# A change to a kernel

A Trainium2 kernel in raw Bass. Each change is traced through the code before it is run; then its result is given, and at the end why.

## The inputs

The reference program's inputs, by name, type and shape:

~~~text
L0_attn_x: float32 [4, 1024, 256]
L0_attn_in_proj_w: float32 [2176, 256]
L0_attn_conv_w: float32 [1024, 1, 4]
L0_attn_conv_b: float32 [1024]
L0_attn_A_param: float32 [16, 64, 64]
L0_attn_ln_w: float32 [1024]
L0_attn_ln_b: float32 [1024]
L0_attn_out_proj_w: float32 [256, 1024]
L0_ffn_router_weight: float32 [16, 256]
L0_ffn_e_bias: float32 [16]
L0_ffn_gate_w: float32 [16, 128, 256]
L0_ffn_up_w: float32 [16, 128, 256]
L0_ffn_down_w: float32 [16, 256, 128]
L0_ffn_sh_gate_w: float32 [256, 256]
L0_ffn_sh_up_w: float32 [256, 256]
L0_ffn_sh_down_w: float32 [256, 256]
~~~

## The kernel

This version passes the check below. Parts that the changes do not touch are left out, as marked.

~~~python
from contextlib import ExitStack
import concourse.bass as bass
from concourse import mybir
P = 128
D = 256
KT = D // P
TOK = 4096
TILE = 512
SUB = TILE // P
NT = TOK // TILE
E = 16
SH = 2
NU = SH + E
GROUPS = 4
EPG = E // GROUPS
NB = TOK // P
GT = (2, 4, 2)
NG = len(GT)
TILE0 = [sum(GT[0:g]) for g in range(NG)]
GB = [SUB * n for n in GT]
GMAX = max(GB)
NP = NB // 2
PAIR0 = [2 * t for t in TILE0]
RP = [(4 * n + E) // 4 * 2 for n in GB]
XG_OF = (0, 1, 0)
XQ = 4
YO = 4
GBUF = 4
PIECES_W = [(0, SH), (SH, SH + 6), (SH + 6, SH + 11), (SH + 11, NU)]
NORMALIZE_AT = {("both", 4): 3, ("both", 6): 4, ("both", 7): 5, ("shared", 8): 6, ("shared", 9): 7}
LATE = (2, 3, 10, 11)
PER = 6
WORDS = [(2 * n + PER - 1) // PER for n in RP]
LOGITS = ((0, 0), (1, 0), (0, 2 * P))
ROUND = 8388608.0
SENTINEL = -3.0e38
TAKEN = -2.0e38
LN_EPS = 1e-5
DI = 1024
CT = DI // P
NST = 64
HALF = P // 2
TAPS = 4
BATCH = 4
PAIRS = DI // 2
COL_Z, COL_BC, COL_CB = DI, 2 * DI, 2 * DI + P
NCOL = 2 * DI + 2 * P
MAX_RATE = 1.25
F32 = mybir.dt.float32
F32R = mybir.dt.float32r
U32 = mybir.dt.uint32
I32 = mybir.dt.int32
ALU = mybir.AluOpType
ACT = mybir.ActivationFunctionType
AX = mybir.AxisListType
def pairs_of_tiles(eng, body):
    for par in range(2):
        body(par, par)
    with eng.Fori(1, NT // 2 - 1) as i:
        for par in range(2):
            body(i * 2 + par, par)
    for par in range(2):
        body(NT - 2 + par, par)
def more(t, ahead):
    return not isinstance(t, int) or t + ahead < NT
def combine_at(g, b):
    return (12 if g == 0 else 4) + 8 * b // 5
def ffn_events():
    for r in range(0, 4):
        yield "route", r
    for r in range(4, 8):
        yield "both", r
    for r in range(8, 12):
        yield "route", r
    for r in (8, 9, 0, 1):
        yield "shared", r
    for r in range(12, 16):
        yield "route", r
    for g in range(NG):
        for i in range(RP[g]):
            yield "routed", (g, i)
    for r in (2, 3, 12, 13, 14, 15, 10, 11):
        yield "shared", r
UNITS_OF = {"route": 0, "both": SH, "shared": SH, "routed": 1}
EVENTS = list(ffn_events())
OUTPUTS = [(kind, n) for kind, n in EVENTS if kind != "route"]
def ffn_block(nc, ctx, whole, consts, label, src, dst, scratch, w, shared_sems, nth):
    ident, upper, ones_m = consts["ident"], consts["upper"], consts["ones"]
    def sb(name, shape, dt=F32):
        return ctx.enter_context(nc.sbuf_tensor(f"{label}_{name}", shape, dt))
    def psum(name, shape):
        return ctx.enter_context(nc.psum_tensor(f"{label}_{name}", shape, F32))
    def sem(name):
        if name not in shared_sems:
            shared_sems[name] = whole.enter_context(nc.semaphore(f"ffn_{name}"))
        return shared_sems[name]
    def sems(name, n):
        return [sem(f"{name}{i}") for i in range(n)]
    xT_ps = psum("xT_ps", [P, 2, TILE])
    gu_ps = psum("gu_ps", [P, 2, TILE])
    hT_ps = psum("hT_ps", [P, 2, TILE])
    y_ps = psum("y_ps", [P, 2, TILE])
    wgu = sb("wgu", [P, NU, KT, 2 * P])
    wd = sb("wd", [P, NU, D])
    wr = sb("wr", [P, KT, E])
    xn = sb("xn", [P, NB, D])
    xin = sb("xin", [P, NT, SUB, D])
    xq = sb("xq", [P, XQ, SUB, D])
    gbuf = sb("gbuf", [P, GBUF, 4, D])
    yo = sb("yo", [P, YO, TILE])
    xT = sb("xT", [P, 2, TILE])
    sg = sb("sg", [P, 2, 2 * P])
    h = sb("h", [P, 2, 2 * P])
    hT = sb("hT", [P, 4, 2 * P])
    blank = gbuf[:, 0]
    bias = sb("bias", [P, E])
    later = sb("later", [P, GROUPS])
    half_neg = sb("half_neg", [P, SUB])
    bn = sb("bn", [P, SUB, 6])
    mv = sb("mv", [P, NT, SUB, 2])
    var = sb("var", [P, NT, SUB])
    rstd = sb("rstd", [P, NT, SUB])
    nbias = sb("nbias", [P, NT, SUB])
    score_of = [sb("score0", [P, GMAX * E]), sb("score1", [P, GMAX * E])]
    sc_of = sb("sc", [P, GMAX * E])
    pmax_of = sb("pmax", [P, GMAX * GROUPS * 2])
    pmin_of = sb("pmin", [P, GMAX * GROUPS * 2])
    top1_of = sb("top1", [P, GMAX * GROUPS])
    mid1_of = sb("mid1", [P, GMAX * GROUPS])
    mid2_of = sb("mid2", [P, GMAX * GROUPS])
    gsum_of = sb("gsum", [P, GMAX * GROUPS])
    grank_of = sb("grank", [P, GMAX * GROUPS])
    beats_of = sb("beats", [P, GMAX * GROUPS])
    gmask_of = sb("gmask", [P, GMAX * GROUPS], U32)
    seek_of = sb("seek", [P, GMAX * (E + 4)])
    found_of = sb("found", [P, GMAX * (E + 4)])
    top8_of = sb("top8", [P, GMAX * 8])
    mask_of = sb("mask", [P, GMAX * E])
    wt_of = sb("wt", [P, GMAX * E])
    tsum_of = sb("tsum", [P, GMAX])
    counts_of = sb("counts", [P, 2 * GMAX * E])
    tot_of = sb("tot", [P, GMAX * E])
    run_of = sb("run", [P, GMAX * E])
    s8_of = sb("s8", [P, GMAX * 8])
    si_of = sb("si", [P, 3 * GMAX * 4], I32)
    tiles = sb("tiles", [P, 4, E])
    seg = [sb(f"seg{g}", [P, E, GB[g]]) for g in range(NG)]
    rows = [sb(f"rows{g}", [P, GB[g], 4], U32) for g in range(NG)]
    w4 = [sb(f"w4_{g}", [P, GB[g], 4]) for g in range(NG)]
    e_of = sb("e_of", [P, 1])
    words = [sb(f"words{g}", [1, WORDS[g]], I32) for g in range(NG)]
    small_in = sem("small_in")
    w_in = sems("w_in", len(PIECES_W))
    init_done = sem("init_done")
    filled = sems("filled", 2)
    x_in = sems("x_in", NT)
    q_in = sems("q_in", XQ)
    var_ready = sem("var_ready")
    rstd_ready = sem("rstd_ready")
    nbias_ready = sem("nbias_ready")
    xn_ready = sem("xn_ready")
    xT_in_psum = sem("xT_in_psum")
    xT_ready = sem("xT_ready")
    logits_in_psum = sem("logits_in_psum")
    score_ready = sem("score_ready")
    mask_ready = sem("mask_ready")
    counts_in_psum = sem("counts_in_psum")
    counts_copied = sem("counts_copied")
    rows_ready = sem("rows_ready")
    weights_ready = sem("weights_ready")
    e_ready = sem("e_ready")
    words_in_psum = sem("words_in_psum")
    words_ready = sem("words_ready")
    scattered = sems("scattered", NG)
    gu_ready = sem("gu_ready")
    silu_done = sem("silu_done")
    h_ready = sem("h_ready")
    hT_in_psum = sem("hT_in_psum")
    hT_done = sems("hT_done", 2)
    y_in_psum = sem("y_in_psum")
    part_out = sem("part_out")
    y_out = sem("y_out")
    yo_stored = sems("yo_stored", YO)
    gathered = sems("gathered", GBUF)
    combined = sem("combined")
    stored = sem("stored")
    chain = sem("chain")
    xg = [scratch["xg"][XG_OF[g]] for g in range(NG)]
    yg = scratch["yg"]
    src_v = src.rearrange("(t p s) d -> t p s d", p=P, s=SUB)
    dst_v = dst.rearrange("(t p s) d -> t p s d", p=P, s=SUB)
    xg_v = [a.rearrange("(q p s) d -> q p s d", p=P, s=SUB) for a in xg]
    yg_v = [a.rearrange("(q p s) d -> q p s d", p=P, s=SUB) for a in yg]
    at_event = {e: k for k, e in enumerate(EVENTS)}
    FINAL = [("shared", r) for r in (2, 3, 12, 13, 14, 15, 10, 11)]
    LAST = [(1, 13), (1, 14), (1, 15)] + [(2, b) for b in range(GB[2])]
    EARLY = [(g, combine_at(g, SUB * (t - TILE0[g]) + SUB - 1) + 3, t) for g in range(2)
             for t in range(TILE0[g], TILE0[g + 1]) if 2 * t + 1 not in LATE]
    EARLY = {(g + 1, i): t for g, i, t in EARLY if i < RP[g + 1]}
    AT_END = [t for t in (4, 1, 6, 5, 7) if t not in EARLY.values()]
    ROUTES = [(k, n) for k, (kind, n) in enumerate(EVENTS) if kind in ("route", "both")]
    COUNT_AT = [("both", 4), ("shared", 0), ("routed", (0, 5))]
    PACK_AT = [("both", 6), ("routed", (0, 1)), ("routed", (0, 9))]
    fresh = nth == 0
    def group_of_pair(r):
        return max(g for g in range(NG) if PAIR0[g] <= r)
    def routed_before(g):
        return sum(RP[0:g])
    def quad_no(g, q):
        return routed_before(g) // 2 + q
    def outputs_before(kinds, yy):
        return sum(kind in kinds for kind, _ in OUTPUTS[0:yy])
    def unit_table():
        j = yy = 0
        table = []
        for k, (kind, n) in enumerate(EVENTS):
            for u in range(UNITS_OF[kind]):
                table.append((kind, n, u, yy))
                j += 1
            yy += kind != "route"
        return table
    UNITS = unit_table()
    def routed_units(j):
        return sum(kind == "routed" for kind, _, _, _ in UNITS[0:j])
    def done_at(j):
        if j < 2:
            return None
        kind, n, u, yy = UNITS[j - 2]
        return (kind, n, yy) if u == UNITS_OF[kind] - 1 else None
    block = ctx.enter_context(nc.Block())
    @block.sync
    def _(sp):
        def load_weights(piece):
            a, b = PIECES_W[piece]
            sp.dma_start(wgu[:, a:b].rearrange("p n k c -> p n (k c)"), w["gate_up"][:, a:b, :]).then_inc(w_in[piece], 16)
            sp.dma_start(wd[:, a:b, :], w["down"][:, a:b, :]).then_inc(w_in[piece], 16)
        def fill(g):
            for q in range(RP[g] // 2):
                sp.dma_start(xg_v[g][q], blank).then_inc(filled[g], 16)
        def load_quad(g, q):
            load = quad_no(g, q)
            if q == 0:
                sp.wait_ge(scattered[g], 16 * 4 * GB[g] * (nth + 1))
            if load >= XQ:
                old = load - XQ
                og = max(i for i in range(NG) if quad_no(i, 0) <= old)
                sp.wait_ge(xT_in_psum, at_event["routed", (og, 2 * (old - quad_no(og, 0)) + 1)] + 1)
            sp.dma_start(xq[:, load % XQ], xg_v[g][q]).then_inc(q_in[load % XQ], 16)
        def store_y(g, i):
            n = routed_before(g) + i
            sp.wait_ge(y_out, n + 1)
            sp.dma_start(yg_v[g][i // 2][:, 2 * (i % 2):2 * (i % 2) + 2, :],
                         yo[:, n % YO, :].rearrange("p (s d) -> p s d", s=2)).then_inc(yo_stored[n % YO], 16)
        def store_tile(t):
            sp.wait_ge(combined, SUB * (t + 1))
            if 2 * t + 1 in LATE:
                sp.wait_ge(part_out, outputs_before(("both", "shared"), [m for _, m in OUTPUTS].index(2 * t + 1)) + 1)
            sp.dma_start(dst_v[t], xin[:, t]).then_inc(stored, 16)
        sp.dma_start(wr[:], w["router"]).then_inc(small_in, 16)
        sp.dma_start(bias[:], w["e_bias"].partition_broadcast(P)).then_inc(small_in, 16)
        for t in range(NT):
            sp.dma_start(xin[:, t], src_v[t]).then_inc(x_in[t], 16)
        load_weights(0)
        if fresh:
            sp.wait_ge(init_done, 2 + NG)
            fill(0)
        for piece in range(1, len(PIECES_W)):
            load_weights(piece)
        if fresh:
            fill(1)
        for q in range(XQ):
            load_quad(0, q)
        for g in range(2):
            for i in range(RP[g]):
                store_y(g, i)
                if i % 2 == 0:
                    if XQ + i // 2 < RP[g] // 2:
                        load_quad(g, XQ + i // 2)
                    else:
                        load_quad(g + 1, XQ + i // 2 - RP[g] // 2)
                if (g, i) in EARLY:
                    store_tile(EARLY[g, i])
        for i in range(RP[2]):
            store_y(2, i)
            if i % 2 == 0 and XQ + i // 2 < RP[2] // 2:
                load_quad(2, XQ + i // 2)
            if (2, i) in EARLY:
                store_tile(EARLY[2, i])
        for t in AT_END:
            store_tile(t)
        sp.wait_ge(stored, 16 * NT)
    @block.gpsimd
    def _(pool):
        G = nc.gpsimd
        pool.wait_ge(consts["ready"], consts["count"])
        G.memset(half_neg[:], -0.5).then_inc(init_done, 1)
        for g in range(NG):
            G.memset(seg[g][:], 1.0).then_inc(init_done, 1)
        pool.wait_ge(init_done, 1 + NG)
        if fresh:
            G.memset(blank, 0.0).then_inc(init_done, 1)
        for g in range(NG):
            G.memset(seg[g][:, :, 0:1], 0.0).then_inc(init_done, 1)
        pool.wait_ge(init_done, 1 + 2 * NG + fresh)
        def rstd_of(t):
            pool.wait_ge(var_ready, t + 1)
            G.tensor_tensor(rstd[:, t], var[:, t], half_neg[:], ALU.pow).then_inc(rstd_ready, 1)
        def scatter(g, b):
            for k in range(4):
                G.indirect_dma_start(xg[g], bass.IndirectOffsetOnAxis(ap=rows[g][:, b, k:k + 1], axis=0),
                                     xn[:, SUB * TILE0[g] + b, :], None, bounds_check=2 * RP[g] * P - 1,
                                     oob_is_err=False).then_inc(scattered[g], 16)
        def scatter_group(g):
            pool.wait_ge(rows_ready, g + 1)
            if fresh and g < 2:
                pool.wait_ge(filled[g], 16 * (RP[g] // 2))
            if XG_OF[g] != g:
                pool.wait_ge(xT_in_psum, at_event["routed", (XG_OF[g], RP[XG_OF[g]] - 1)] + 1)
            for b in range(GB[g]):
                scatter(g, b)
                if g == 0 and b in (1, 2):
                    rstd_of(5 + b)
        def gather_group(g):
            upto = routed_before(g + 1)
            for s in range(YO):
                pool.wait_ge(yo_stored[s], 16 * len(range(s, upto, YO)))
            for b in range(GB[g]):
                n = SUB * TILE0[g] + b
                if n >= GBUF:
                    pool.wait_ge(combined, n - GBUF + 1)
                for k in range(4):
                    G.indirect_dma_start(gbuf[:, n % GBUF, k, :], None, yg[g],
                                         bass.IndirectOffsetOnAxis(ap=rows[g][:, b, k:k + 1], axis=0),
                                         bounds_check=2 * RP[g] * P - 1,
                                         oob_is_err=False).then_inc(gathered[n % GBUF], 16)
        for t in range(6):
            rstd_of(t)
        scatter_group(0)
        scatter_group(1)
        scatter_group(2)
        gather_group(0)
        gather_group(1)
        gather_group(2)
    @block.scalar
    def _(act):
        A = nc.scalar
        def normalize(t):
            act.wait_ge(x_in[t], 16)
            act.wait_ge(nbias_ready, t + 1)
            for s in range(SUB):
                A.activation(xn[:, t * SUB + s, :], xin[:, t, s, :], ACT.Identity, bias=nbias[:, t, s:s + 1],
                             scale=rstd[:, t, s:s + 1]).then_inc(xn_ready, 1)
        def take_xT(k):
            act.wait_ge(xT_in_psum, k + 1)
            A.copy(xT[:, k % 2], xT_ps[:, k % 2]).then_inc(xT_ready, 1)
        def squash(g):
            act.wait_ge(logits_in_psum, PAIR0[g] + 2 * GT[g])
            if g == 2:
                act.wait_ge(weights_ready, 1)
            bank, col = LOGITS[g]
            A.activation(score_of[g % 2][:, 0:GB[g] * E], hT_ps[:, bank, col:col + GB[g] * E],
                         ACT.Sigmoid).then_inc(score_ready, 1)
        def silu(j):
            act.wait_ge(gu_ready, j + 1)
            if UNITS[j][0] == "routed":
                A.activation(sg[:, j % 2, :].rearrange("p (s i) -> p s i", s=2),
                             gu_ps[:, j % 2].rearrange("p (s c) -> p s c", s=2)[:, :, 0:P], ACT.Silu).then_inc(silu_done, 1)
            else:
                A.activation(sg[:, j % 2, :], gu_ps[:, j % 2, 0:2 * P], ACT.Silu).then_inc(silu_done, 1)
        def take_y(g, i, yy):
            n = routed_before(g) + i
            act.wait_ge(y_in_psum, yy + 1)
            if n >= YO:
                act.wait_ge(yo_stored[n % YO], 16 * (n // YO))
            A.copy(yo[:, n % YO, :], y_ps[:, yy % 2]).then_inc(y_out, 1)
        normalize(0)
        take_xT(0)
        normalize(1)
        j = 0
        for k, (kind, n) in enumerate(EVENTS):
            if (kind, n) == ("route", 3):
                squash(0)
                normalize(2)
            if k + 1 < len(EVENTS):
                take_xT(k + 1)
            if (kind, n) == ("route", 11):
                squash(1)
            if (kind, n) == ("route", 15):
                squash(2)
            if (kind, n) in NORMALIZE_AT:
                normalize(NORMALIZE_AT[kind, n])
            for u in range(UNITS_OF[kind]):
                silu(j)
                if done_at(j) and done_at(j)[0] == "routed":
                    take_y(*done_at(j)[1], done_at(j)[2])
                j += 1
    @block.vector
    def _(dve):
        V = nc.vector
        links = [0]
        def link(ins):
            links[0] += 1
            ins.then_inc(chain, 1)
            dve.wait_ge(chain, links[0])
        def new_chain():
            dve.sem_clear(chain)
            links[0] = 0
        def statistics(t):
            new_chain()
            dve.wait_ge(x_in[t], 16)
            for s in range(SUB):
                link(V.bn_stats(bn[:, s, :], xin[:, t, s, :]))
            for s in range(SUB):
                link(V.bn_aggr(mv[:, t, s, :], bn[:, s, :]))
            V.tensor_scalar(var[:, t], mv[:, t, :, 1], LN_EPS, None, ALU.add).then_inc(var_ready, 1)
        def shift_of(t):
            dve.wait_ge(rstd_ready, t + 1)
            V.scalar_tensor_tensor(out=nbias[:, t], in0=mv[:, t, :, 0], scalar=-1.0, in1=rstd[:, t],
                                   op0=ALU.mult, op1=ALU.mult).then_inc(nbias_ready, 1)
        def by_block(tile, g, c):
            return tile[:, 0:GB[g] * c].rearrange("p (s c) -> p s c", c=c)
        def by_group(tile, g):
            return tile[:, 0:GB[g] * E].rearrange("p (s g c) -> p s g c", g=GROUPS, c=EPG)
        def pair_of(tile, g):
            return tile[:, 0:GB[g] * GROUPS * 2].rearrange("p (s g c) -> p s g c", g=GROUPS, c=2)
        def route_group_sums(g):
            new_chain()
            dve.wait_ge(score_ready, g + 1)
            v, pmax, pmin = by_group(sc_of, g), pair_of(pmax_of, g), pair_of(pmin_of, g)
            top1, mid1, mid2, gsum = (by_block(a, g, GROUPS) for a in (top1_of, mid1_of, mid2_of, gsum_of))
            link(V.tensor_tensor(by_block(sc_of, g, E), by_block(score_of[g % 2], g, E),
                                 bias[:].unsqueeze(1).broadcast_to([P, GB[g], E]), ALU.add))
            link(V.tensor_tensor(pmax, v[:, :, :, 0:EPG:2], v[:, :, :, 1:EPG:2], ALU.max))
            link(V.tensor_tensor(pmin, v[:, :, :, 0:EPG:2], v[:, :, :, 1:EPG:2], ALU.min))
            link(V.tensor_tensor(top1, pmax[:, :, :, 0], pmax[:, :, :, 1], ALU.max))
            link(V.tensor_tensor(mid1, pmax[:, :, :, 0], pmax[:, :, :, 1], ALU.min))
            link(V.tensor_tensor(mid2, pmin[:, :, :, 0], pmin[:, :, :, 1], ALU.max))
            link(V.tensor_tensor(mid1, mid1, mid2, ALU.max))
            link(V.tensor_tensor(gsum, top1, mid1, ALU.add))
        def route_group_ranks(g):
            new_chain()
            gsum, grank, beats, gmask = (by_block(a, g, GROUPS) for a in (gsum_of, grank_of, beats_of, gmask_of))
            seek = by_block(seek_of, g, E + 4)
            link(V.tensor_copy(grank, later[:].unsqueeze(1).broadcast_to([P, GB[g], GROUPS])))
            for d in range(1, GROUPS):
                m = GROUPS - d
                link(V.tensor_tensor(beats[:, :, 0:m], gsum[:, :, 0:m], gsum[:, :, d:], ALU.is_ge))
                link(V.tensor_tensor(grank[:, :, d:], grank[:, :, d:], beats[:, :, 0:m], ALU.add))
                link(V.tensor_tensor(grank[:, :, 0:m], grank[:, :, 0:m], beats[:, :, 0:m], ALU.subtract))
            link(V.tensor_scalar(gmask, grank, 2.0, None, ALU.is_lt))
            link(V.memset(seek[:, :, 0:E], 0.0))
            link(V.copy_predicated(seek[:, :, 0:E].rearrange("p s (g c) -> p s g c", c=EPG),
                                   gmask.unsqueeze(3).broadcast_to([P, GB[g], GROUPS, EPG]), by_group(sc_of, g)))
        def route_top_experts(g):
            new_chain()
            seek, found, top8 = by_block(seek_of, g, E + 4), by_block(found_of, g, E + 4), by_block(top8_of, g, 8)
            for s in range(GB[g]):
                ins = V.max(top8[:, s, :], seek[:, s, :])
            link(ins)
            link(V.memset(top8[:, :, 4:8], SENTINEL))
            for s in range(GB[g]):
                ins = V.match_replace(found[:, s, :], top8[:, s, :], seek[:, s, :], TAKEN)
            link(ins)
            V.tensor_tensor(by_block(mask_of, g, E), found[:, :, 0:E], seek[:, :, 0:E],
                            ALU.not_equal).then_inc(mask_ready, 1)
        def copy_counts(g, k):
            dve.wait_ge(counts_in_psum, g + 1)
            V.tensor_copy(counts_of[:, 0:2 * GB[g] * E], xT_ps[:, k % 2, 0:2 * GB[g] * E]).then_inc(counts_copied, 1)
            dve.wait_ge(counts_copied, g + 1)
        def place_bases(g):
            new_chain()
            tot = tot_of[:, 0:E * GB[g]].rearrange("p (e s) -> p e s", e=E)
            run = run_of[:, 0:E * GB[g]].rearrange("p (e s) -> p e s", e=E)
            total = counts_of[:, GB[g] * E:2 * GB[g] * E].rearrange("p (s e) -> p e s", e=E)
            link(V.tensor_copy(tot, total))
            link(V.tensor_tensor_scan(run.rearrange("p e s -> p (e s)"), seg[g][:].rearrange("p e s -> p (e s)"),
                                      tot.rearrange("p e s -> p (e s)"), 0.0, ALU.mult, ALU.add))
            link(V.tensor_scalar(tiles[:, 0], run[:, :, GB[g] - 1], 1.0 / P, 63.5 / P, ALU.mult, ALU.add))
            link(V.tensor_scalar(tiles[:, 0], tiles[:, 0], ROUND, None, ALU.add))
            link(V.tensor_scalar(tiles[:, 0], tiles[:, 0], -ROUND, None, ALU.add))
            link(V.tensor_tensor_scan(tiles[:, 1], ones_m[:, 0:E], tiles[:, 0], 0.0, ALU.mult, ALU.add))
            link(V.tensor_tensor(tiles[:, 2], tiles[:, 1], tiles[:, 0], ALU.subtract))
            link(V.tensor_scalar(tiles[:, 2], tiles[:, 2], float(P), 1.0, ALU.mult, ALU.add))
            link(V.tensor_tensor(run, run, tot, ALU.subtract))
            link(V.tensor_tensor(run, run, tiles[:, 2].unsqueeze(2).broadcast_to([P, E, GB[g]]), ALU.add))
        def place_rows(g):
            new_chain()
            run = run_of[:, 0:E * GB[g]].rearrange("p (e s) -> p s e", e=E)
            slot, s8, n = by_block(sc_of, g, E), by_block(s8_of, g, 8), 4 * GB[g]
            s0, s1, s2 = (si_of[:, i * n:(i + 1) * n] for i in range(3))
            link(V.tensor_tensor(slot, by_block(counts_of, g, E), run, ALU.add))
            link(V.tensor_tensor(slot, slot, by_block(mask_of, g, E), ALU.mult))
            for s in range(GB[g]):
                ins = V.max(s8[:, s, :], slot[:, s, :])
            link(ins)
            link(V.tensor_scalar(s0.rearrange("p (s k) -> p s k", k=4), s8[:, :, 0:4], -1.0, None, ALU.add))
            link(V.tensor_scalar(s1, s0, 7, 3, ALU.logical_shift_right, ALU.bitwise_and))
            link(V.tensor_scalar(s2, s0, P - 1, 2, ALU.bitwise_and, ALU.logical_shift_left))
            link(V.tensor_scalar(s0, s0, 0x7ffffe00, None, ALU.bitwise_and))
            link(V.tensor_tensor(s1, s1, s2, ALU.bitwise_or))
            V.tensor_tensor(rows[g][:].rearrange("p s k -> p (s k)").bitcast(I32), s0, s1,
                            ALU.bitwise_or).then_inc(rows_ready, 1)
        def name_tiles(g):
            new_chain()
            if g:
                dve.wait_ge(words_ready, g)
            link(V.tensor_tensor(tiles[:, 3], tiles[:, 1], consts["row_no"][:, 0:1].broadcast_to([P, E]), ALU.is_le))
            link(V.tensor_reduce(e_of[:], tiles[:, 3], AX.X, ALU.add))
            V.tensor_scalar(e_of[:], e_of[:], float(E - 1), None, ALU.min).then_inc(e_ready, 1)
        def copy_words(g, k):
            dve.wait_ge(words_in_psum, g + 1)
            V.tensor_copy(words[g][:], xT_ps[0:1, k % 2, 0:WORDS[g]]).then_inc(words_ready, 1)
        def route_weights(g):
            new_chain()
            wt, tsum = by_block(wt_of, g, E), tsum_of[:, 0:GB[g]]
            link(V.tensor_tensor(wt, by_block(mask_of, g, E), by_block(score_of[g % 2], g, E), ALU.mult))
            link(V.tensor_reduce(tsum, wt, AX.X, ALU.add))
            link(V.tensor_scalar(tsum, tsum, 1e-20, None, ALU.add))
            link(V.reciprocal(tsum, tsum))
            link(V.tensor_scalar(tsum, tsum, 1.25, None, ALU.mult))
            V.tensor_tensor(wt, wt, tsum.unsqueeze(2).broadcast_to([P, GB[g], E]), ALU.mult).then_inc(weights_ready, 1)
            dve.wait_ge(weights_ready, g + 1)
        def order_weights(g, ks):
            new_chain()
            same, slot, s8 = by_block(tot_of, g, E), by_block(sc_of, g, E), by_block(s8_of, g, 8)
            for k in ks:
                link(V.tensor_tensor(same, slot, s8[:, :, k:k + 1].broadcast_to([P, GB[g], E]), ALU.is_equal))
                link(V.tensor_tensor(same, same, by_block(wt_of, g, E), ALU.mult))
                link(V.tensor_reduce(w4[g][:, :, k], same, AX.X, ALU.add))
        def gate(j):
            dve.wait_ge(silu_done, j + 1)
            if UNITS[j][0] == "routed":
                V.tensor_tensor(h[:, j % 2, :].rearrange("p (s i) -> p s i", s=2),
                                gu_ps[:, j % 2].rearrange("p (s c) -> p s c", s=2)[:, :, P:2 * P],
                                sg[:, j % 2, :].rearrange("p (s i) -> p s i", s=2), ALU.mult).then_inc(h_ready, 1)
            else:
                V.tensor_tensor(hT[:, j % 4], gu_ps[:, j % 2, 2 * P:4 * P], sg[:, j % 2, :], ALU.mult).then_inc(hT_done[j % 2], 1)
        def take_hT(j):
            dve.wait_ge(hT_in_psum, routed_units(j) + 1)
            V.tensor_copy(hT[:, j % 4], hT_ps[:, j % 2, 0:2 * P]).then_inc(hT_done[j % 2], 1)
        def take_part(r, yy):
            dve.wait_ge(y_in_psum, yy + 1)
            if r in LATE:
                dve.wait_ge(combined, 2 * r + 2)
            part = xin[:, r // 2, 2 * (r % 2):2 * (r % 2) + 2, :].rearrange("p s d -> p (s d)")
            V.scalar_tensor_tensor(out=part, in0=y_ps[:, yy % 2], scalar=0.5, in1=part,
                                   op0=ALU.mult, op1=ALU.add).then_inc(part_out, 1)
        def combine(g, b):
# ... lines 549 to 551 left out
            if r not in LATE:
                dve.wait_ge(part_out, outputs_before(("both", "shared"), [m for _, m in OUTPUTS].index(r)) + 1)
            dve.wait_ge(gathered[n % GBUF], 64 * (nth * NB // GBUF + n // GBUF + 1))
            for k in range(4):
                ins = V.scalar_tensor_tensor(out=xin[:, n // SUB, n % SUB, :], in0=gbuf[:, n % GBUF, k, :],
# ... lines 557 to 654 left out
    def _(pe):
        T = nc.tensor
# ... lines 657 to 675 left out
        def x_of(k, s, d):
            c = (2 * d + s) * P
            return xT[:, k % 2, c:c + P]
        def router(k, r):
            pe.wait_ge(xT_ready, k + 1)
            g = group_of_pair(r)
            if r == PAIR0[2]:
                pe.wait_ge(score_ready, 1)
            bank, col = LOGITS[g]
            col += 2 * (r - PAIR0[g]) * E
            for s in range(2):
                for d in range(KT):
                    last = T.matmul(hT_ps[:, bank, col + s * E:col + (s + 1) * E], x_of(k, s, d), wr[:, d, :],
                                    start=(d == 0), stop=(d == KT - 1))
            last.then_inc(logits_in_psum, 1)
        def weight(of, e):
            if isinstance(e, int):
                return of[:, e, :]
            return of[:, bass.ds(e + SH, 1), :].rearrange("p o c -> p (o c)")
# ... lines 695 to 710 left out
        def turn_h(j):
            if UNITS[j][1] == (0, 0):
                pe.wait_ge(score_ready, NG)
            pe.wait_ge(h_ready, routed_units(j) + 1)
            for s in range(2):
                last = T.transpose(hT_ps[:, j % 2, s * P:(s + 1) * P], h[:, j % 2, s * P:(s + 1) * P], ident[:])
            last.then_inc(hT_in_psum, 1)
# ... lines 718 to 733 left out
        def count(g, k):
            pe.wait_ge(mask_ready, g + 1)
            m, n = mask_of[:, 0:GB[g] * E], GB[g] * E
            T.matmul(xT_ps[:, k % 2, 0:n], upper[:], m, start=True, stop=True)
            T.matmul(xT_ps[:, k % 2, n:2 * n], ones_m[:], m, start=True, stop=True).then_inc(counts_in_psum, 1)
        def pack(g, k):
            pe.wait_ge(e_ready, g + 1)
            T.matmul(xT_ps[0:1, k % 2, 0:WORDS[g]], e_of[:], consts["nibble"][:, 0:WORDS[g]],
                     start=True, stop=True).then_inc(words_in_psum, 1)
        def load_word(g, q):
            return pe.value_load(words[g][0:1, q:q + 1], min_val=0, max_val=(1 << 4 * PER) - 1)
# ... lines 745 to 785 left out
def attn_block(nc, ctx, whole, consts, label, src, dst, scratch, w, used):
    ident = consts["ident"]
    def sb(name, shape, dt=F32):
        return ctx.enter_context(nc.sbuf_tensor(f"{label}_{name}", shape, dt))
    def psum(name, shape):
        return ctx.enter_context(nc.psum_tensor(f"{label}_{name}", shape, F32))
    def sem(name):
        return whole.enter_context(nc.semaphore(f"{label}_{name}"))
# ... lines 794 to 809 left out
    flag = sb("flag", [P, 1], I32)
    half_neg = sb("half_neg", [P, SUB])
    x_ln = sb("x_ln", [P, SUB, D])
    xn = sb("xn", [P, SUB, D])
# ... lines 814 to 839 left out
    S = sb("S", [P, DI])
# ... lines 841 to 866 left out
    def after(eng, name, count):
        if not isinstance(count, int) or count > 0:
            eng.wait_ge(s[name], count)
    def settle(eng):
        eng.wait_ge(s["init_p"], INIT_P)
    src_v = src.rearrange("(s p) d -> p s d", p=P)
    dst_v = dst.rearrange("(s p) d -> p s d", p=P)
    HALF_COL = NCOL // 2
    PIECES = [(HALF_COL, NCOL), (0, HALF_COL)]
    SPLIT = [(0, 3 * P), (3 * P, HALF_COL)]
# ... lines 877 to 881 left out
    INIT_P = 19
# ... lines 883 to 885 left out
        def load_x(t):
            if isinstance(t, int):
                if t:
                    sp.wait_ge(s["ln_read"], t)
                sp.dma_start(x_ln[:], src_v[:, t * SUB:(t + 1) * SUB, :]).then_inc(s["x_in"], 16)
            else:
                at = sp.snap(t * SUB)
                sp.wait_ge(s["ln_read"], t)
                sp.dma_start(x_ln[:], src_v[:, bass.ds(at, SUB), :]).then_inc(s["x_in"], 16)
# ... lines 895 to 912 left out
        def tile_of(v, t):
            if isinstance(t, int):
                return v[:, t * SUB:(t + 1) * SUB, :]
            return v[:, bass.ds(sp.snap(t * SUB), SUB), :]
        def keep_bc(t, par):
            settle(sp)
            with sp.If(general == 1):
                sp.wait_ge(s["bc_copied"], 2 * (t + 1))
                sp.dma_start(bcg[par], bc[:]).then_inc(s["gbc_out"], 16)
        keep_bc(0, 0)
        def store(t):
            settle(sp)
            to = tile_of(dst_v, t)
            sp.wait_ge(s["out_added"], SUB * (t + 1))
            sp.dma_start(to, x_res[:]).then_inc(s["stored"], 16)
        def load_res(t):
            settle(sp)
            of = tile_of(src_v, t)
            after(sp, "stored", 16 * t)
            sp.dma_start(x_res[:], of).then_inc(s["res_in"], 16)
# ... lines 933 to 968 left out
    def _(pool):
        links = [0]
        def link(ins):
            links[0] += 1
            ins.then_inc(s["pchain"], 1)
            pool.wait_ge(s["pchain"], links[0])
        def new_chain():
            pool.sem_clear(s["pchain"])
            links[0] = 0
        G = nc.gpsimd
        made = [0]
        def make(ins):
            made[0] += 1
            ins.then_inc(s["init_p"], 1)
            pool.wait_ge(s["init_p"], made[0])
# ... lines 984 to 994 left out
        make(G.memset(expo[hi, 3, :], 0.0))
        make(G.memset(half_neg[:], -0.5))
        make(G.memset(zeros[:], 0.0))
        make(G.memset(upper_twice[:], 0.0))
        make(G.affine_select(out=upper_twice[:].rearrange("p (i n) -> p i n", i=2),
                             in_=upper_twice[:].rearrange("p (i n) -> p i n", i=2), compare_op=ALU.not_equal, fill=1.0,
                             base=-HALF, pattern=[[0, 2], [-1, HALF]], channel_multiplier=1))
# ... lines 1002 to 1004 left out
        make(G.affine_select(out=causal[:], in_=causal[:], compare_op=ALU.is_ge, fill=0, base=0, pattern=[[1, P]],
                             channel_multiplier=-1))
        make(G.affine_select(out=pick[:, 0:1], in_=ones[:, 0:1], compare_op=ALU.is_ge, fill=0.0, base=HALF - 1,
                             pattern=[[0, 1]], channel_multiplier=-1))
        make(G.affine_select(out=pick[:, 1:2], in_=ones[:, 0:1], compare_op=ALU.is_ge, fill=0.0, base=-HALF,
                             pattern=[[0, 1]], channel_multiplier=1))
        def rstd_of(t):
            pool.wait_ge(s["var_ready"], t + 1)
            G.tensor_tensor(rstd[:], var[:], half_neg[:], ALU.pow).then_inc(s["rstd_ready"], 1)
        def scale_bc(t, par, parts=range(4)):
            pool.wait_ge(s["bc_copied"], 2 * (t + 1))
            for i in parts:
                k, n = ((0, P), (1, P), (0, HALF), (1, HALF))[i]
                to = g[0:n, i, :] if i < 3 else c_twice[0:HALF, par, :]
                G.tensor_tensor(to.rearrange("p (q t) -> p q t", q=SUB),
                                bc[0:n, k, :].rearrange("p (q t) -> p q t", q=SUB),
                                tab[0:n, i, :].unsqueeze(1).broadcast_to([n, SUB, P]), ALU.mult).then_inc(s["g_ready"], 1)
        def rest_of_m(t, par):
            pool.wait_ge(s["m_hi_ready"], t + 1)
            G.tensor_tensor(m_lo[:, par], m_full[:], m_hi[:, par].bitcast(F32), ALU.subtract).then_inc(s["m_lo_ready"], 1)
# ... lines 1025 to 1062 left out
        def tile(t, par):
            nx = 1 - par
            for q in range(SUB):
# ... lines 1066 to 1077 left out
                pool.wait_ge(s["yvar_ready"], c + 1)
                link(G.tensor_tensor(yrstd[:], yvar[:], half_neg[:, 0:1], ALU.pow))
                G.tensor_tensor(ynb[:], yneg[:], yrstd[:], ALU.mult).then_inc(s["ynb_ready"], 1)
                if q == 0 and more(t, 1):
# ... lines 1082 to 1092 left out
    def _(act):
        A = nc.scalar
# ... lines 1095 to 1105 left out
        def round_xT(t, par):
            act.wait_ge(s["xT_in_psum"], t + 1)
            A.copy(xT_hi[:, par], mm_ps[:]).then_inc(s["xT_hi_ready"], 1)
        def copy_bc(t, par, i):
            act.wait_ge(s["bc_in_psum"], 2 * t + i + 1)
            after(act, "g_ready", 4 * t)
            A.copy(bc[:, i, :], mm_ps[:, i, :]).then_inc(s["bc_copied"], 1)
        def round_g(t, par):
            act.wait_ge(s["g_ready"], 4 * (t + 1))
            A.copy(g1_hi[:, par, :], g[:, 0, :]).then_inc(s["g_hi_ready"], 1)
            A.copy(g23_hi[:, 0, :], g[:, 1, :]).then_inc(s["g_hi_ready"], 1)
            A.copy(g23_hi[0:HALF, 1, :], g[0:HALF, 2, :]).then_inc(s["g_hi_ready"], 1)
            A.copy(c_twice[HALF:P, par, :], g[HALF:P, 0, :]).then_inc(s["g_hi_ready"], 1)
        def round_bo(t, par):
            act.wait_ge(s["bo_in_psum"], t + 1)
            A.copy(bo_hi[:, par].rearrange("p q t -> p (q t)"), mm_ps[:, 0, :]).then_inc(s["bo_hi_ready"], 1)
        def round_m(t, par):
            act.wait_ge(s["m_masked"], t + 1)
            A.copy(m_hi[:, par], m_full[:]).then_inc(s["m_hi_ready"], 1)
        def copy_xp(t, par, j):
            act.wait_ge(s["xp_in_psum"], CT * t + j + 1)
            after(act, "conv_done", CT * t + j - 1)
            A.copy(raw[:, j % 2, TAPS - 1:], mm_ps[:, j % 2, :])
            A.activation(xs[:, par, j, :], mm_ps[:, j % 2, :], ACT.Identity, bias=vecs[:, 0, j:j + 1],
                         scale=taps[:, j, TAPS - 1:TAPS]).then_inc(s["raw_ready"], 1)
        def silu_x(t, par, j):
            act.wait_ge(s["conv_done"], CT * t + j + 1)
            A.activation(xs[:, par, j, :], xs[:, par, j, :], ACT.Silu).then_inc(s["xs_ready"], 1)
        def round_ynT(c):
            act.wait_ge(s["yn_in_psum"], c + 1)
            after(act, "out_in_psum", c)
            A.copy(ynT_hi[:].rearrange("p c t -> p (c t)"), zy_ps[:].rearrange("p b t -> p (b t)")).then_inc(s["ynT_hi_ready"], 1)
        def round_X(c):
            act.wait_ge(s["X_in_psum"], c + 1)
            after(act, "y_in_psum", c)
            A.copy(X_hi[:], xu_ps[:].rearrange("p b t -> p (b t)")).then_inc(s["X_hi_ready"], 1)
        def normalize_y(c):
            act.wait_ge(s["ynb_ready"], c + 1)
            A.activation(yn[:], yn[:], ACT.Identity, bias=ynb[:, 0:1], scale=yrstd[:, 0:1]).then_inc(s["yn_ready"], 1)
        def silu_z(c):
            act.wait_ge(s["z_in_psum"], c + 1)
            after(act, "y_gated", c)
            A.activation(sz[:], zy_ps[:].rearrange("p b t -> p (b t)"), ACT.Silu).then_inc(s["z_ready"], 1)
# ... lines 1149 to 1237 left out
    def _(dve):
        V = nc.vector
        links = [0]
        def link(ins):
            links[0] += 1
            ins.then_inc(s["chain"], 1)
            dve.wait_ge(s["chain"], links[0])
        def new_chain():
            dve.sem_clear(s["chain"])
            links[0] = 0
        def statistics(t):
            new_chain()
            dve.wait_ge(s["x_in"], 16 * (t + 1))
            for i in range(SUB):
                link(V.bn_stats(bn[:, i, :], x_ln[:, i, :]))
            for i in range(SUB):
                link(V.bn_aggr(mv[:, i, :], bn[:, i, :]))
            V.tensor_scalar(var[:], mv[:, :, 1], LN_EPS, None, ALU.add).then_inc(s["var_ready"], 1)
        def normalize(t):
            dve.wait_ge(s["rstd_ready"], t + 1)
            after(dve, "xT_in_psum", t)
            for i in range(SUB):
                V.tensor_scalar(xn[:, i, :], x_ln[:, i, :], mv[:, i, 0:1], rstd[:, i:i + 1],
                                ALU.subtract, ALU.mult).then_inc(s["xn_ready"], 1)
            dve.wait_ge(s["xn_ready"], SUB * (t + 1))
            V.memset(bn[:, 0, 0:1], 0.0).then_inc(s["ln_read"], 1)
        def rest_of_xT(t, par):
            dve.wait_ge(s["xT_hi_ready"], t + 1)
            V.tensor_tensor(xT_lo[:, par], mm_ps[:], xT_hi[:, par].bitcast(F32), ALU.subtract).then_inc(s["xT_lo_ready"], 1)
        def rest_of_g(t, par):
            dve.wait_ge(s["g_hi_ready"], 4 * (t + 1))
            for i in range(3):
                gh_, gl_, n = ((g1_hi[:, par, :], g1_lo[:, par, :], P), (g23_hi[:, 0, :], g23_lo[:, 0, :], P),
                               (g23_hi[:, 1, :], g23_lo[:, 1, :], HALF))[i]
                V.tensor_tensor(gl_[0:n], g[0:n, i, :], gh_[0:n].bitcast(F32), ALU.subtract).then_inc(s["g_lo_ready"], 1)
        def rest_of_bo(t, par):
            dve.wait_ge(s["bo_hi_ready"], t + 1)
            V.tensor_tensor(bo_lo[:, par].rearrange("p q t -> p (q t)"), mm_ps[:, 0, :],
                            bo_hi[:, par].rearrange("p q t -> p (q t)").bitcast(F32), ALU.subtract).then_inc(s["bo_lo_ready"], 1)
        def mask_m(t, par):
            settle(dve)
            dve.wait_ge(s["m_in_psum"], t + 1)
            after(dve, "m_lo_ready", t)
            V.copy_predicated(m_full[:], causal[:].unsqueeze(1).broadcast_to([P, SUB, P]),
                              mm_ps[:, 1, :].rearrange("p (q t) -> p q t", q=SUB)).then_inc(s["m_masked"], 1)
# ... lines 1283 to 1295 left out
        def rest_of_ynT(c):
            dve.wait_ge(s["ynT_hi_ready"], c + 1)
            V.tensor_tensor(ynT_lo[:].rearrange("p c t -> p (c t)"), zy_ps[:].rearrange("p b t -> p (b t)"),
                            ynT_hi[:].rearrange("p c t -> p (c t)").bitcast(F32), ALU.subtract).then_inc(s["ynT_lo_ready"], 1)
        def add_out(t, c, q):
            dve.wait_ge(s["out_in_psum"], c + 1)
            dve.wait_ge(s["res_biased"], t + 1)
            V.tensor_tensor(x_res[:, q, :], xu_ps[:, 0, 0:D], x_res[:, q, :], ALU.add).then_inc(s["out_added"], 1)
# ... lines 1304 to 1342 left out
        def rest_of_X(c):
            dve.wait_ge(s["X_hi_ready"], c + 1)
            V.tensor_tensor(X_lo[:], xu_ps[:].rearrange("p b t -> p (b t)"), X_hi[:].bitcast(F32),
                            ALU.subtract).then_inc(s["X_lo_ready"], 1)
        rest_of_X(0)
        def statistics_y(c):
            new_chain()
            dve.wait_ge(s["y_gated"], c + 1)
            link(V.bn_stats(ybn[:, 0, :], yn[:, 0:TILE]))
            link(V.bn_stats(ybn[:, 1, :], yn[:, TILE:2 * TILE]))
            link(V.bn_aggr(ymv[:], ybn[:]))
            V.tensor_scalar(yneg[:], ymv[:, 0:1], -1.0, None, ALU.mult)
            V.tensor_scalar(yvar[:], ymv[:, 1:2], LN_EPS, None, ALU.add).then_inc(s["yvar_ready"], 1)
# ... lines 1356 to 1436 left out
        def product(out, w_hi, w_lo, x_hi, x_lo, start, stop):
            nc.tensor.matmul(out, w_hi, x_hi, start=start, stop=False)
            nc.tensor.matmul(out, w_hi, x_lo, start=False, stop=False)
            return nc.tensor.matmul(out, w_lo, x_hi, start=False, stop=stop)
        def transpose_xn(t):
            pe.wait_ge(s["xn_ready"], SUB * (t + 1))
            after(pe, "raw_ready", CT * t)
            for k in range(KT):
                for i in range(SUB):
                    last = nc.tensor.transpose(mm_ps[:, k, i * P:(i + 1) * P], xn[:, i, k * P:(k + 1) * P], ident[:])
            last.then_inc(s["xT_in_psum"], 1)
        def project(out, col, par):
            for k in range(KT):
                last = product(out, win_hi[:, k, col:col + P], win_lo[:, k, col:col + P], xT_hi[:, par, k, :],
                               xT_lo[:, par, k, :], k == 0, k == KT - 1)
            return last
        def project_bc(t, par):
            for i, col in enumerate((COL_BC, COL_CB)):
                if isinstance(t, int) and t == 0:
                    pe.wait_ge(s["xT_lo_ready"], 1)
                else:
                    pe.wait_ge(s["raw_ready"], CT * t + i + 1)
                project(mm_ps[:, i, :], col, par).then_inc(s["bc_in_psum"], 1)
        def project_x(t, par, j, before, count):
            pe.wait_ge(s[before], count)
            project(mm_ps[:, j % 2, :], j * P, par).then_inc(s["xp_in_psum"], 1)
# ... lines 1463 to 1478 left out
        def transpose_yn(c):
            pe.wait_ge(s["z_ready"], min(c + 2, SUB * NT) if isinstance(c, int) else c + 2)
            pe.wait_ge(s["yn_ready"], c + 1)
            for j in range(CT):
                last = nc.tensor.transpose(zy_ps[:, j // SUB, (j % SUB) * P:(j % SUB + 1) * P], yn[:, j * P:(j + 1) * P], ident[:])
            last.then_inc(s["yn_in_psum"], 1)
        def project_out(c):
            pe.wait_ge(s["ynT_lo_ready"], c + 1)
            pe.wait_ge(s["S_ready"], min(c + 2, SUB * NT) if isinstance(c, int) else c + 2)
            for j in range(CT):
                for i in range(2):
                    nc.tensor.matmul(xu_ps[:, 0, 0:D], ynT_hi[:, j, :], wout[:, j, i, :], start=(j == 0 and i == 0), stop=False)
                last = nc.tensor.matmul(xu_ps[:, 0, 0:D], ynT_lo[:, j, :], wout[:, j, 0, :], start=False,
                                        stop=(j == CT - 1))
            last.then_inc(s["out_in_psum"], 1)
        def project_z(c, par, q, n):
            if n == 0:
                after(pe, "ynT_lo_ready", c - 1)
            col = COL_Z + n * TILE
            for k in range(KT):
                xh, xl = xT_hi[:, par, k, q * P:(q + 1) * P], xT_lo[:, par, k, q * P:(q + 1) * P]
                last = product(zy_ps[:, n, :], xh, xl, win_hi[:, k, col:col + TILE], win_lo[:, k, col:col + TILE],
                               k == 0, k == KT - 1)
            if n == 1:
                last.then_inc(s["z_in_psum"], 1)
        def transpose_x(t, c, par, q):
            if q == 0:
                pe.wait_ge(s["xs_ready"], CT * (t + 1))
            if isinstance(c, int) and c < 2:
                after(pe, "S_ready", c)
            for j in tuple(range(SUB, CT)) + tuple(range(SUB)):
                if j == 0 and not (isinstance(c, int) and c < 2):
                    pe.wait_ge(s["out_added"], c - 1)
                last = nc.tensor.transpose(xu_ps[:, j // SUB, (j % SUB) * P:(j % SUB + 1) * P],
                                           xs[:, par, j, q * P:(q + 1) * P], ident[:])
            last.then_inc(s["X_in_psum"], 1)
# ... lines 1515 to 1626 left out
def program(nc, x, in_proj, out_proj, conv_w, conv_b, ln_w, ln_b, A, A_pairs, gate_up, down, router, e_bias, out):
    def scratch(name, shape):
        return nc.dram_tensor(name, shape, F32, kind="Internal").ap()
# ... lines 1630 to 1633 left out
    with ExitStack() as whole:
        def const(name, shape):
            return whole.enter_context(nc.sbuf_tensor(name, shape, F32))
        ident, upper, ones = const("ident", [P, P]), const("upper", [P, P]), const("ones", [P, P])
        row_no, nibble = const("row_no", [P, 1]), const("nibble", [P, max(WORDS)])
        ready = whole.enter_context(nc.semaphore("ident_ready"))
        pool, steps = nc.gpsimd, [0]
        def step(ins):
            steps[0] += 1
            ins.then_inc(ready, 1)
            pool.wait_ge(ready, steps[0])
# ... lines 1645 to 1668 left out
def kernel(**inputs):
# ... lines 1670 to 1673 left out
    def channels(name):
        a = i[name].reshape(CT, P, -1).transpose(1, 0, 2)
        return a if a.shape[2] > 1 else a[:, :, 0]
# ... lines 1677 to 1683 left out
    arrays = dict(
# ... lines 1685 to 1691 left out
        A=i[attn + "A_param"].reshape(DI, NST),
# ... lines 1693 to 1700 left out
    for name, a in arrays.items():
        data[f"in_{name}"] = np.ascontiguousarray(a)
        args.append(nc.dram_tensor(f"in_{name}", a.shape, mybir.dt.from_np(a.dtype), kind="ExternalInput").ap())
    args.append(nc.dram_tensor("out", (TOK, D), F32, kind="ExternalOutput").ap())
# ... lines 1705 to 1708 left out
~~~

## The check

Each version is built for the chip and then run in the instruction-level simulator with its race detector on. The run must end, and the outputs must be finite and agree with the reference within bounds. A version can fail by a data race, a semaphore race, a deadlock, NaN or inf, wrong values, a read of memory that it has not written, or a refusal by the build. The simulator fills memory that was never written with NaN and refuses most reads of bytes that still belong to an earlier tile. The race detector takes semaphore waits and drains, with what follows from them, as order. Queue order serves between TensorE's matmuls and transposes, except in the row-tile case below; on another engine it does not order a compute instruction's write after an earlier compute instruction's read, whatever the distance. It also counts as data races, when nothing orders them, two engines on one PSUM bank and 32-partition quadrant, reads included; two matmuls from different row tiles of one tiling mode into one bank and quadrant; and two Pool instructions in which different Q7 cores both read or both write the same 16 partitions, the cores being counted from each operand's start partition. A wait on an engine's compute instruction covers its earlier compute instructions. Most reads of SBUF or PSUM bytes last written under another tensor's name are refused, padding included.

## Change 1, to the kernel above

~~~diff
--- before.py
+++ after.py
@@ -26,6 +26,9 @@
 XQ = 4
 YO = 4
 GBUF = 4
+REST_SCATTER = (1, 2)
+REST_GATHER = (0, 1)
+REST_EVERY = 4
 PIECES_W = [(0, SH), (SH, SH + 6), (SH + 6, SH + 11), (SH + 11, NU)]
 NORMALIZE_AT = {("both", 4): 3, ("both", 6): 4, ("both", 7): 5, ("shared", 8): 6, ("shared", 9): 7}
 LATE = (2, 3, 10, 11)
@@ -116,6 +119,7 @@
     bias = sb("bias", [P, E])
     later = sb("later", [P, GROUPS])
     half_neg = sb("half_neg", [P, SUB])
+    idle = sb("idle", [P, SUB])
     bn = sb("bn", [P, SUB, 6])
     mv = sb("mv", [P, NT, SUB, 2])
     var = sb("var", [P, NT, SUB])
@@ -152,6 +156,7 @@
     small_in = sem("small_in")
     w_in = sems("w_in", len(PIECES_W))
     init_done = sem("init_done")
+    rested = sem("rested")
     filled = sems("filled", 2)
     x_in = sems("x_in", NT)
     q_in = sems("q_in", XQ)
@@ -305,8 +310,15 @@
         def rstd_of(t):
             pool.wait_ge(var_ready, t + 1)
             G.tensor_tensor(rstd[:, t], var[:, t], half_neg[:], ALU.pow).then_inc(rstd_ready, 1)
+        rests = [0]
+        def rest():
+            rests[0] += 1
+            G.tensor_tensor(idle[:], ones_m[:, 0:SUB], half_neg[:], ALU.pow).then_inc(rested, 1)
+            pool.wait_ge(rested, rests[0])
         def scatter(g, b):
             for k in range(4):
+                if g in REST_SCATTER and k % REST_EVERY == 0 and b + k:
+                    rest()
                 G.indirect_dma_start(xg[g], bass.IndirectOffsetOnAxis(ap=rows[g][:, b, k:k + 1], axis=0),
                                      xn[:, SUB * TILE0[g] + b, :], None, bounds_check=2 * RP[g] * P - 1,
                                      oob_is_err=False).then_inc(scattered[g], 16)
@@ -329,6 +341,8 @@
                 if n >= GBUF:
                     pool.wait_ge(combined, n - GBUF + 1)
                 for k in range(4):
+                    if g in REST_GATHER and k % REST_EVERY == 0 and b + k:
+                        rest()
                     G.indirect_dma_start(gbuf[:, n % GBUF, k, :], None, yg[g],
                                          bass.IndirectOffsetOnAxis(ap=rows[g][:, b, k:k + 1], axis=0),
                                          bounds_check=2 * RP[g] * P - 1,
~~~

### Trace

1. The hunks in order.
 - Hunk 1 adds the constants `REST_SCATTER = (1, 2)`, `REST_GATHER = (0, 1)` and `REST_EVERY = 4`.
 - Hunk 2 adds an SBUF tensor `idle`, [P, SUB] F32, between `half_neg` and `bn`.
 - Hunk 3 adds a semaphore `rested` through `sem`, so it lives in `shared_sems`.
 - Hunk 4 adds the counter `rests`, the function `rest()` (a Pool `tensor_tensor` into `idle`, then a wait on `rested`), and a call inside `scatter`.
 - Hunk 5 adds the same call inside `gather_group`.

2. Constants. `REST_EVERY` is 4 and `k` runs over 0..3, so `k % REST_EVERY == 0` holds only at k = 0. There `b + k` equals b, so a rest happens once per block with b ≥ 1. With GT = (2, 4, 2), GB = [8, 16, 8]. The printed code uses none of the three names for anything else.

3. Space for `idle`. It takes 16 bytes per partition. The large tensors are wgu 36864, wd 18432, wr 128, xn 32768, xin 32768, xq 16384, gbuf 16384, yo 8192, xT 4096, sg 2048, h 2048 and hT 4096, together 174208. Bias through nbias add 832, and the routing scratch from score to si adds 16448. Tiles, seg, rows, w4, e_of and words add 3452. The sum is 194940, and the constants add 1596, giving 196536. The Trainium skill's SBUF page leaves about 208 KiB, or 212992 bytes, so some 16 KiB remain. The tensors after `idle` shift by a multiple of 4 bytes, which keeps their element alignment.

4. Operands of the new instruction: `G.tensor_tensor(idle[:], ones_m[:, 0:SUB], half_neg[:], ALU.pow)`. All three are SBUF, F32, [128, 4], and Pool touches no PSUM. The operation and dtype are those of `rstd_of`. The value is 1 to the power -0.5, which is 1, so no NaN arises.

5. Who writes the inputs? `half_neg` comes from `G.memset(half_neg[:], -0.5).then_inc(init_done, 1)`, followed by `pool.wait_ge(init_done, 1 + NG)`. Could that wait pass without the half_neg memset? The increments before it are exactly 1 + NG = 4, so it needs all of them. `ones_m` is `consts["ones"]`, and Pool starts with `pool.wait_ge(consts["ready"], consts["count"])`. The fill of the constants is left out, but `count` and `place_bases` already read that tensor whole or in its first 16 columns. Columns 0..3 lie inside that range, and nothing printed rewrites either input later. TensorE or VectorE reading the ones at the same time is read against read in SBUF.

6. Does anybody read `idle`? No line does. Its only accesses are Pool writes, so neither NaN fill nor a stale tensor name can be read through it. Consecutive writes: rest n is followed by `pool.wait_ge(rested, rests[0])`, so rest n+1 is issued only after rest n is complete. This orders the write after write, and all eight Q7 cores keep their own partitions because every operand starts at partition 0.

7. Count of `rested` in one block. `scatter_group(0)` has g = 0, not in (1, 2), so it adds none. In `scatter_group(1)`, b = 0 gives none, b = 1 makes rests = 1 and waits for 1, b = 8 waits for 8, and b = 15 waits for 15. `scatter_group(2)` has b = 1..7 and waits for 16..22. `gather_group(0)` continues with 23..29, and `gather_group(1)` with b = 1..15 with 30..44. `gather_group(2)` adds none. Every wait asks for exactly the number of increments issued before it, each by one. Only Pool increments and only Pool waits, so no foreign increment can meet a wait.

8. What about a second ffn block? `rests = [0]` restarts, while the semaphore object is kept by `if name not in shared_sems`. Is it zero again? The printed waits show two families. `scattered` and `gathered` carry `nth` in their counts: `16 * 4 * GB[g] * (nth + 1)` and `64 * (nth * NB // GBUF + n // GBUF + 1)`. All others start from zero in every block, for instance `pool.wait_ge(rows_ready, g + 1)`, `pool.wait_ge(var_ready, t + 1)` and `init_done` with `1 + NG`. Something between blocks therefore returns those to zero, and it sits in left-out code. Whether it walks the shared dictionary or a fixed list is not printed. `rested` has the form of `rows_ready`, `var_ready` and `init_done`: compute increments, registered in the same dictionary. At the block's end its last increment has been waited for by Pool at 44, so a clear behind the block's end finds nothing in flight. No printed line shows it being missed.

9. Deadlock. Could the wait inside `rest()` hold up something Pool itself needs? It waits only for the Pool instruction just before it, whose inputs need no other engine. That instruction carries no wait of its own. Pool's order of scatters and gathers is unchanged; the cycles to test are therefore those that existed before, with only a local delay added. One candidate is the gather side. `pool.wait_ge(combined, n - GBUF + 1)` stands before the k loop, and the rest comes after it, so block b's gathers are issued once the rest finishes. The Vector side waits for `gathered`, which still arrives.

10. Effect on the DMAs. The rest separates two blocks' DMAs in issue. It neither moves nor removes a wait for `filled`, `xT_in_psum`, `yo_stored` or `combined`. The totals of `scattered[g]` remain 16·4·GB[g], which the sync engine's `load_quad` expects. `gathered[n % GBUF]` still gets 64 per block. The DMAs do not touch `idle`, and `rows[g]` was waited for through `rows_ready` in `scatter_group`.

11. Neighbours on Pool. `rstd_of(6)` and `rstd_of(7)` fall in group 0, where no rest runs. The preceding `tensor_tensor` instructions write `rstd`, disjoint from `idle` and from both inputs of the rest. `half_neg` is shared by reads only, with the same core split. No read-after-write exists between a rest and its neighbours.

12. Semaphore budget. The ffn set printed counts 59 names, and `rested` makes 60, plus `ident_ready`. The attention set is left out in part and its semaphores are kept per label, so the total cannot be formed. The Trainium skill gives 256 per core. A single extra one exceeds it only if the passing version stood exactly at its limit.

13. Weighing. No printed fault remains. The riskiest new access is the repeated write of `idle` under a semaphore shared across blocks. Within a block, `pool.wait_ge(rested, rests[0])` closes it. Across blocks it rests on the unseen reset that every similar counter needs. If that reset missed `rested`, the waits of the second block would be met early, which would point to a data race between consecutive writes of `idle`. The forecast is that the version passes, with unchanged values.

Verdict before the run: it passes the check (chance of passing: 90 in 100).

### Result

The version passed the check. It also gave the right result on a Trainium2 chip.

## Why change 1 passed

A near version deadlocked:

~~~text
DeadlockException: Deadlock detected!
simulate(): machine quiescent with 27 timeline(s) still parked — deadlock:
  core 0 I-18784: parked on SemWait { wait: SyncWait { sync_type: semaphore, id: 139, ant_name: Some("ffn_scattered1"), wait_mode: sem_ge_imm, wait_value: Some(2048), wait_reg: None }, receive_overhead_ns: 0 }
  core 0 I-19151: parked on SemWait { wait: SyncWait { sync_type: semaphore, id: 107, ant_name: Some("ffn_rested"), wait_mode: sem_ge_imm, wait_value: Some(45), wait_reg: None }, receive_overhead_ns: 8 }
[cut]
~~~

From that version to this one:

~~~diff
--- before.py
+++ after.py
@@ -30,5 +30,4 @@
 REST_GATHER = (0, 1)
 REST_EVERY = 4
-RESTS = sum(GB[g] * 4 // REST_EVERY - 1 for g in REST_SCATTER + REST_GATHER)
 PIECES_W = [(0, SH), (SH, SH + 6), (SH + 6, SH + 11), (SH + 11, NU)]
 NORMALIZE_AT = {("both", 4): 3, ("both", 6): 4, ("both", 7): 5, ("shared", 8): 6, ("shared", 9): 7}
@@ -316,5 +315,5 @@
             rests[0] += 1
             G.tensor_tensor(idle[:], ones_m[:, 0:SUB], half_neg[:], ALU.pow).then_inc(rested, 1)
-            pool.wait_ge(rested, RESTS * nth + rests[0])
+            pool.wait_ge(rested, rests[0])
         def scatter(g, b):
             for k in range(4):
~~~

The change adds a Pool wait on a semaphore that both ffn blocks share, so its place of greatest risk is the second block. There `rests = [0]` starts again, and `pool.wait_ge(rested, rests[0])` is right only if `rested` is also back at zero.

The near version counted across blocks instead: `pool.wait_ge(rested, RESTS * nth + rests[0])`. With GB = [8, 16, 8], RESTS is 15 + 7 + 7 + 15 = 44. The message shows `ffn_rested` parked at 45 = 44·1 + 1, the first rest of the block with nth = 1. Had the 44 increments of the first block survived, that rest would have made 45. The reset had removed them (its code is left out), so the semaphore likely stood at 1.

Pool then never issued the rest of group 1's scatters. `ffn_scattered1` is parked at 2048 = 16·4·16·2, the `(nth + 1)` count of a semaphore that does carry over. The local count needs only the increment just issued. The rule comes from the code and the message: a wait's base must match whether its semaphore is cleared between blocks.

The trace in hindsight. The forecast was right. Step 8 decided it: it set the two carried families, `scattered` and `gathered`, against the counters that start from zero, and placed `rested` with the latter. That rested on left-out code. The near version's message settles it: a wait for 45 could not be met after 44 increments in the first block. Step 7's 44 rests per block recount correctly.

Step 3 is false in one number: "Bias through nbias add 832". With `idle` the span is 848, so the total is 196552 bytes and not 196536; about 16 KiB still remain. Step 12's doubt about the semaphore total is settled by the build having passed.

To carry over. When a change adds a counted wait on a semaphore shared by repeated blocks, check whether that semaphore is cleared between blocks or carries over, and that the wait's base matches; the counts of neighbouring semaphores in the same dictionary show both kinds.
